# A change to a kernel

A Trainium2 kernel in Tile. Each change is traced through the code before it is run; then its result is given, and at the end why.

## The kernel

This version passes the check below. Parts that the changes do not touch are left out, as marked.

~~~python
import heapq
import itertools
import math
from contextlib import ExitStack
import concourse.bass as bass
import concourse.tile as tile
from concourse import mybir
from concourse._compat import with_exitstack
from concourse.masks import make_identity
F32 = mybir.dt.float32
F32R = mybir.dt.float32r
AF = mybir.ActivationFunctionType
ALU = mybir.AluOpType
AX = mybir.AxisListType
PSUM = bass.MemoryType.PSUM
DRAM = bass.MemoryType.DRAM
P = 128
T = 512
GROUP = 8
HEADS = 8
D = 32
QUAD = 4
KG = HEADS * D // P
EPS = 1e-5
def group_norm_scales(nc, small, psum_tile, stats, gmat, eps_t, out):
    KC = stats.shape[1]
    mv = [small.tile([P, 2], F32, name=f"gn_mv{k}") for k in range(KC)]
    e = [small.tile([P, 2], F32, name=f"gn_e{k}") for k in range(KC)]
    out += [small.tile([P, 2], F32, name=f"gn_sc{k}") for k in range(KC)]
# ... lines 30 to 32 left out
    ps = psum_tile()
# ... lines 34 to 42 left out
    ps = psum_tile()
    for k in range(KC):
        nc.tensor.matmul(ps[:, k : k + 1], lhsT=gmat, rhs=e[k][:, 1:2], start=True, stop=True)
    yield
    for k in range(KC):
        nc.scalar.activation(e[k][:, 0:1], ps[:, k : k + 1], AF.Ln, bias=eps_t)
        nc.scalar.activation(out[k][:, 1:2], e[k][:, 0:1], AF.Exp, scale=-0.5)
class Slots:
    def __init__(self):
        self.now = 0
        self.waiting = []
    def start(self, slot, gen):
        self.waiting.append([slot, gen])
    def run(self):
        for entry in list(self.waiting):
            if entry[0] <= self.now:
                try:
                    entry[0] = self.now + (next(entry[1]) or 1)
                except StopIteration:
                    self.waiting.remove(entry)
        self.now += 1
class Ring:
    def __init__(self, pool, shape, name, bufs, dtype=F32, free=False):
        self.make = lambda: pool.tile(shape, dtype, name=name, tag=name, bufs=bufs)
        self.bufs, self.free = bufs, free
        self.asked = 0
        self.given = []
class Buf:
    def __init__(self, ring=None, parts=1, tile=None):
        self.ring, self.parts, self.tile = ring, parts, tile
        self.left, self.free, self.given = 0, 0.0, False
    def __getitem__(self, part):
        return (self, part)
class Plan:
    HANDOVER = 0.2
    TABLE = 1.3
    TABLES = {"exp": "natural_log_exp_and_others", "gelu": "gelu_and_others", "silu": "silu_and_others"}
    class Task:
        pass
    def __init__(self, nc):
        self.nc = nc
        self.tasks = []
        self.writer, self.readers = {}, {}
    @staticmethod
    def keys(items):
        for item in items:
            if isinstance(item, Buf):
                for part in range(item.parts):
                    yield item, part
            else:
                yield item
    def add(self, engine, due, cost, emit, reads=(), writes=(), tables=(), lands=0.0):
        if engine == "SP" and due < 32:
            cost = min(cost, 0.8)
        task = Plan.Task()
        task.engine, task.due, task.cost, task.emit = engine, due, cost, emit
        task.tables, task.lands, task.at = tables, lands, len(self.tasks)
        deps = set()
        reads, writes = list(self.keys(reads)), list(self.keys(writes))
        for key in reads:
            deps.add(self.writer.get(key))
        for key in writes:
            deps.add(self.writer.get(key))
            deps.update(self.readers.get(key, ()))
        for key in reads:
            self.readers.setdefault(key, []).append(task)
        for key in writes:
            self.writer[key], self.readers[key] = task, []
        deps -= {None, task}
        task.deps, task.behind = len(deps), []
        task.ready, task.start = 0.0, None
        for dep in deps:
            dep.behind.append(task)
        task.bufs = list({id(b): b for b, _ in reads + writes}.values())
        for buf in task.bufs:
            if buf.ring and not buf.left:
                buf.turn = buf.ring.asked
                buf.ring.asked += 1
            buf.left += 1
        self.tasks.append(task)
    def room(self, task, now):
        for buf in task.bufs:
            ring = buf.ring
            if not ring or buf.given:
                continue
            if not ring.free and len(ring.given) < buf.turn:
                return False
            if len(ring.given) >= ring.bufs:
                old = ring.given[-ring.bufs]
                if old.left or old.free > now:
                    return False
        return True
    def order(self):
        waiting = {}
        for task in self.tasks:
            waiting.setdefault(task.engine, [])
            if not task.deps:
                waiting[task.engine].append(task)
        free = dict.fromkeys(waiting, 0.0)
        times, now = [0.0], 0.0
        table = None
        out = []
        dues = sorted(self.tasks, key=lambda task: task.due)
        oldest = 0
        while len(out) < len(self.tasks):
            now = heapq.heappop(times)
            while times and times[0] <= now:
                heapq.heappop(times)
            for engine, tasks in waiting.items():
                if free[engine] > now:
                    continue
                while dues[oldest].start is not None and oldest + 1 < len(dues):
                    oldest += 1
                best = None
                for task in tasks:
                    if task.ready <= now and task.due <= dues[oldest].due + HORIZON:
                        rank = (task.due + (SWITCH if task.tables and table not in task.tables else 0), task.at)
                        if (best is None or rank < best[0]) and self.room(task, now):
                            best = rank, task
                if best is None:
# ... lines 163 to 167 left out
                end = now + task.cost
                if task.tables and table not in task.tables:
                    table = task.table = task.tables[0]
                    end += self.TABLE
                task.start = now
                free[engine] = end
                done = end + task.lands
                heapq.heappush(times, end)
                heapq.heappush(times, now)
                task.new = [buf for buf in task.bufs if buf.ring and not buf.given]
                for buf in task.new:
                    buf.ring.given.append(buf)
                    buf.given = True
                for buf in task.bufs:
                    buf.left -= 1
                    buf.free = max(buf.free, done + self.HANDOVER)
                    if not buf.left:
                        heapq.heappush(times, buf.free)
                for other in task.behind:
                    other.deps -= 1
                    other.ready = max(other.ready, done + (0 if other.engine == engine else self.HANDOVER))
                    if not other.deps:
                        waiting[other.engine].append(other)
                        heapq.heappush(times, other.ready)
        return out
    def issue(self):
        for task in self.order():
            if task.table:
                self.nc.scalar.preload_act_table_set(self.TABLES[task.table])
            for buf in task.new:
                buf.tile = buf.ring.make()
            task.emit()
SWITCH = 6
HORIZON = 24
QKV = 16
@with_exitstack
def mamba_stage(ctx, tc, xs, stats_out, consts, w, outs, scratch):
    nc = tc.nc
    ident, gmat, lnmat, eps_t = consts
    IMAGES = len(xs)
    C, L = xs[0].shape
    KC = C // P
    NT = L // T
    DI = w["conv_w"].shape[0]
    KD = DI // P
    R = w["W_dtT"].shape[0]
    NP = w["W_xpT"].shape[1]
    N = (NP - R) // 2
    HID = w["W1T"].shape[1]
    KH = HID // P
    TAPS = w["conv_w"].shape[2]
    HALO = TAPS - 1
    NQ = N // QUAD
    PQ = P // QUAD
    LOW = 64
    NS = LOW + NP
    sc = ctx.enter_context(tc.tile_pool(name="l0r", bufs=2))
    wp = ctx.enter_context(tc.tile_pool(name="l0w", bufs=1))
    sb = ctx.enter_context(tc.tile_pool(name="l0s", bufs=2))
    dr = ctx.enter_context(tc.tile_pool(name="l0d", bufs=2, space=DRAM))
    ps = ctx.enter_context(tc.tile_pool(name="l0ps", bufs=2, space=PSUM))
    def ring(name, bufs, n=1, pool=None, rows=P, dtype=F32, free=False):
        return Ring(pool or sb, [rows, T] if n == 1 else [rows, n, T], name, bufs, dtype, free)
    mm = ring("mm", 3, pool=ps, free=True)
    r_yn = ring("yn", 3, KC)
    r_u, r_z = ring("u", KD + 1, pool=sc), ring("z", KD, pool=sc)
    r_xm = Ring(sc, [P, HALO + T], "xm", 3)
    r_tmp = ring("tmp", 3, pool=sc, free=True)
    r_lw, r_dt = ring("lw", 2, pool=sc), ring("dt", 2, pool=sc)
    r_dtr, r_dtur = ring("dt_rep", 4, 2, pool=sc), ring("dtu_rep", 4, 2, pool=sc)
    r_b, r_c = ring("b", NQ, pool=sc), ring("c", NQ, pool=sc)
    r_da0, r_da1 = ring("da0", 3, pool=sc), ring("da1", 2, pool=ps)
    r_bn, r_dbu1 = ring("bn", 2, pool=ps), ring("dbu1", 3, pool=sc)
    r_h, r_y = ring("h", 5, 2, pool=sc), ring("y", 1, pool=ps)
    r_proj, r_bc = ring("proj", 2), ring("bc", 1, rows=NP, pool=sc)
    r_hid, r_xb = ring("hid", 1, KH), ring("x_back", 1, KC)
    r_gn = Ring(sb, [P, 8], "gn", 2)
    plan = Plan(nc)
    add = plan.add
    def image_tile(x, t):
        return x.rearrange("(k p) l -> p k l", p=P)[:, :, bass.ts(t, T)]
    stats_in = [wp.tile([P, KC, NT, nc.vector.BN_STATS_DIM], F32, name=f"stats_in{b}") for b in range(IMAGES)]
    stats_bufs = [Buf(parts=KC * NT, tile=s) for s in stats_in + stats_out]
    def first(b, t, due):
        xt = Buf(r_h)
        load = lambda: nc.sync.dma_start(xt.tile, image_tile(xs[b], t))
        stats = lambda k: nc.vector.bn_stats(stats_in[b][:, k, t, :], xt.tile[:, k, :])
        if b == 0:
            xt.tile = r_h.make()
            load()
            for k in range(KC):
                stats(k)
            return
        add("SP", due, 0.8, load, [], [xt], lands=3.0)
        for k in range(KC):
            add("DVE", due, 0.7, lambda k=k: stats(k), [xt], [stats_bufs[b][k * NT + t]])
    with tc.manual_schedule():
        for t in range(NT):
            first(0, t, 0)
        first_yn = Buf(r_yn, KC)
        first_yn.tile, first_yn.given = r_yn.make(), True
        r_yn.given.append(first_yn)
        nc.sync.dma_start(first_yn.tile, image_tile(xs[0], 0))
    def load_rows(name, src, k):
        t = wp.tile([P, k, src.shape[1]], F32, name=name)
        nc.sync.dma_start(t, src.rearrange("(k p) f -> p k f", p=P))
        return t
    def load_vec(name, src, k):
        t = wp.tile([P, k], F32, name=name)
        nc.sync.dma_start(t, src.rearrange("(k p) -> p k", p=P))
        return t
    gamma = load_vec("gamma", w["gamma"], KC)
    beta = load_vec("beta", w["beta"], KC)
    conv_w = wp.tile([P, KD, TAPS], F32, name="conv_w")
# ... lines 282 to 286 left out
    neg_a = wp.tile([P, KD, QUAD, NQ], F32, name="neg_a")
    nc.sync.dma_start(neg_a, w["A_log"].rearrange("p (k j q) -> p k j q", k=KD, j=QUAD))
    w_dt32 = r_yn.make()[:R, 0, :]
    nc.sync.dma_start(w_dt32, w["W_dtT"])
# ... lines 291 to 295 left out
    sum4 = wp.tile([P, PQ], F32, name="sum4")
# ... lines 297 to 301 left out
    diag_d = wp.tile([P, KD, P], F32, name="diag_d")
    for k in range(KD):
        nc.vector.tensor_scalar_mul(diag_d[:, k, :], perm, d_vec[:, k : k + 1])
    taps = wp.tile([P, KD, TAPS, P], F32, name="taps")
# ... lines 306 to 308 left out
    w_dt = wp.tile([NS, 2, DI], F32R, name="w_dt")
    nc.gpsimd.memset(w_dt.bitcast(F32), 0.0)
    pick = wp.tile([NS, NQ, P], F32R, name="pick")
    for row in (0, LOW):
        rows = slice(row, row + R)
        nc.vector.tensor_copy(w_dt[rows, 0, :], w_dt32)
        nc.vector.tensor_sub(w_dt[rows, 1, :], w_dt32, w_dt[rows, 0, :].bitcast(F32))
    nc.vector.tensor_copy(pick.rearrange("r q p -> r (q p)"), pick32)
    projs = [wp.tile([NS, T], F32R, name=f"proj{i}") for i in range(2)]
    for t in projs:
        nc.gpsimd.memset(t.bitcast(F32), 0.0)
    r_proj.make = itertools.cycle(projs).__next__
    w_out, w_1, w_2 = (
        wp.tile([P, k, C if name != "w_1" else HID], F32, name=name)
# ... lines 323 to 325 left out
    def load_late():
        nc.sync.dma_start(b_qkv, w["qkv_b"].rearrange("(k p) -> p k", p=P))
        for tile_, name in ((w_out, "W_outT"), (w_1, "W1T"), (w_2, "W2T")):
            nc.sync.dma_start(tile_, w[name].rearrange("(k p) f -> p k f", p=P))
    state = wp.tile([P, IMAGES, KD, QUAD, NQ], F32, name="state")
    nc.vector.memset(state, 0.0)
    halo = wp.tile([P, IMAGES, KD, HALO], F32, name="halo")
# ... lines 333 to 335 left out
    scales = wp.tile([P, IMAGES + 1, KC, 2], F32, name="scales")
    scales_buf = Buf(parts=(IMAGES + 1) * KC, tile=scales)
    stored = [Buf() for _ in range(IMAGES * NT)]
    b_qkv = wp.tile([P, 3 * KC], F32, name="b_qkv")
    def matmul(out, pairs):
        for i, (lhsT, rhs) in enumerate(pairs):
            nc.tensor.matmul(out, lhsT=lhsT, rhs=rhs, start=(i == 0), stop=(i == len(pairs) - 1))
    def group_norm(b, k, due):
# ... lines 344 to 346 left out
        def aggregate():
            nc.vector.bn_aggr(s.tile[:, 0:2], (stats_in + stats_out)[b][:, k, :, :].rearrange("p a s -> p (a s)"))
        def spread():
            nc.vector.tensor_copy(s.tile[:, 2:3], p1.tile[:, 0:1])
            nc.vector.tensor_sub(s.tile[:, 3:4], s.tile[:, 0:1], s.tile[:, 2:3])
            nc.vector.scalar_tensor_tensor(
                s.tile[:, 4:5], s.tile[:, 3:4], s.tile[:, 3:4], s.tile[:, 1:2], ALU.mult, ALU.add
            )
        def root():
            nc.scalar.activation(s.tile[:, 5:6], p2.tile[:, 0:1], AF.Ln, bias=eps_t)
            nc.scalar.activation(scales[:, b, k, 1:2], s.tile[:, 5:6], AF.Exp, scale=-0.5)
        def shift():
            nc.vector.scalar_tensor_tensor(
                scales[:, b, k, 0:1], s.tile[:, 2:3], -1.0, scales[:, b, k, 1:2], ALU.mult, ALU.mult
            )
        add("DVE", due, 0.4, aggregate, [stats_bufs[b][k * NT + t] for t in range(NT)], [s])
        add("PE", due, 0.4, lambda: matmul(p1.tile[:, 0:1], [(gmat, s.tile[:, 0:1])]), [s], [p1])
        add("DVE", due, 0.6, spread, [p1], [s])
        add("PE", due, 0.4, lambda: matmul(p2.tile[:, 0:1], [(gmat, s.tile[:, 4:5])]), [s], [p2])
        add("ACT", due, 0.6, root, [p2], [s, out], ("exp",))
        add("DVE", due, 0.2, shift, [s], [out])
    class Tile:
        pass
    tiles = [Tile() for _ in range(IMAGES * NT)]
    STEPS = KD * NQ * 2
    def front(i):
        b, t = divmod(i, NT)
        d = tiles[i]
        due = i * STEPS
        yn = d.yn = Buf(r_yn, KC) if i else first_yn
        def norm(k):
            y = yn.tile[:, k, :]
            nc.scalar.activation(y, y, AF.Identity, bias=scales[:, b, k, 0:1], scale=scales[:, b, k, 1:2])
        if i:
            add("SP", due - 46, 1.7, lambda: nc.sync.dma_start(yn.tile, image_tile(xs[b], t)), [], [yn], lands=3.3)
        for k in range(KC):
            add("ACT", due - 41, 0.75, lambda k=k: norm(k), [yn[k], scales_buf[b * KC + k]], [yn[k]])
        mean = Buf(mm)
        add("PE", due - 40, 1.8, lambda: matmul(mean.tile, [(lnmat, yn.tile[:, k, :]) for k in range(KC)]), [yn], [mean])
        sq = [Buf(r_tmp) for _ in range(KC)]
        var = Buf(mm)
        for k in range(KC):
            def centre(k=k):
                nc.vector.tensor_sub(yn.tile[:, k, :], yn.tile[:, k, :], mean.tile)
            add("DVE", due - 39, 0.7, centre, [mean], [yn[k]])
            square = lambda k=k: nc.scalar.activation(sq[k].tile, yn.tile[:, k, :], AF.Square)
            add("ACT", due - 38, 0.65, square, [yn[k]], [sq[k], var] if k == 0 else [sq[k]])
        def rstd():
            nc.scalar.activation(var.tile, var.tile, AF.Ln, bias=eps_t)
            nc.scalar.activation(var.tile, var.tile, AF.Exp, scale=-0.5)
        add("PE", due - 37, 1.9, lambda: matmul(var.tile, [(lnmat, s.tile) for s in sq]), sq, [var])
        add("ACT", due - 36, 1.25, rstd, [], [var], ("exp",))
        for k in range(KC):
            def scale(k=k):
                y = yn.tile[:, k, :]
                nc.vector.scalar_tensor_tensor(y, y, gamma[:, k : k + 1], var.tile, ALU.mult, ALU.mult)
            def shift(k=k):
                y = yn.tile[:, k, :]
                nc.scalar.activation(y, y, AF.Identity, bias=beta[:, k : k + 1])
            add("DVE", due - 35, 0.75, scale, [var], [yn[k]])
            add("ACT", due - 34, 0.75, shift, [], [yn[k]])
        d.u = [Buf(r_u) for _ in range(KD)]
        for k in range(KD):
            conv(d, b, k, due - 33 + 4 * k)
        pp, bc = Buf(mm), Buf(r_bc)
        proj = d.proj = Buf(r_proj)
        d.bc = Buf(parts=1)
        def project():
            matmul(pp.tile[:NP, :], [(w_xp[:, k, :], d.u[k].tile) for k in range(KD)])
        def halves():
            nc.vector.tensor_sub(proj.tile[LOW:NS, :], pp.tile[:NP, :], proj.tile[:NP, :].bitcast(F32))
        def store_bc():
            d.bc.tile = dr.tile([2 * N, T], F32, name="bc_dram")
            nc.sync.dma_start(d.bc.tile, bc.tile[R:NP, :])
        add("PE", due - 14, 3.6, project, d.u, [pp, proj, bc])
        add("ACT", due - 13, 0.6, lambda: nc.scalar.copy(proj.tile[:NP, :], pp.tile[:NP, :]), [pp], [proj])
        add("ACT", due - 13, 0.6, lambda: nc.scalar.copy(bc.tile, pp.tile[:NP, :]), [pp], [bc])
        add("SP", due - 12, 0.4, store_bc, [bc], [d.bc], lands=1.6)
        add("DVE", due - 12, 0.7, halves, [pp, proj], [proj])
        d.dt, d.dtu = [None] * KD, [None] * KD
        for k in range(KD):
            softplus(d, k, due - 12 + 3 * k + (4 if k else 0))
    def conv(d, b, k, due):
        px, pc, xm = Buf(mm), Buf(mm), Buf(r_xm, 2)
        h = halo_buf[b * KD + k]
        def project():
            matmul(px.tile, [(w_in[:, c, bass.ts(k, P)], d.yn.tile[:, c, :]) for c in range(KC)])
        def convolve():
            matmul(pc.tile, [(taps[:, k, j, :], xm.tile[:, j : j + T]) for j in range(TAPS)])
        def silu():
            nc.scalar.activation(d.u[k].tile, pc.tile, AF.Silu, bias=conv_b[:, k : k + 1])
        add("PE", due, 1.8, project, [d.yn], [px, xm])
        add("POOL", due, 0.2, lambda: nc.gpsimd.tensor_copy(xm.tile[:, 0:HALO], halo[:, b, k, :]), [h], [xm[0]])
        add("ACT", due + 1, 0.6, lambda: nc.scalar.copy(xm.tile[:, HALO:], px.tile), [px], [xm[1]])
        add("POOL", due + 2, 0.2, lambda: nc.gpsimd.tensor_copy(halo[:, b, k, :], xm.tile[:, T:]), [xm], [h])
        add("PE", due + 2, 3.6, convolve, [xm], [pc, d.u[k]])
        add("ACT", due + 4, 0.6, silu, [pc], [d.u[k]], ("silu",))
    def softplus(d, k, due):
        pd, dt, lw, w1 = Buf(mm), Buf(r_dt), Buf(r_lw), Buf(r_tmp)
        bias = b_dt[:, k : k + 1]
        d.dt[k], d.dtu[k] = Buf(), Buf()
        def exps():
            nc.scalar.activation(dt.tile, pd.tile, AF.Relu, bias=bias)
            nc.scalar.activation(pd.tile, pd.tile, AF.Abs, bias=bias)
            nc.scalar.activation(pd.tile, pd.tile, AF.Exp, scale=-1.0)
        def logs():
            nc.scalar.activation(lw.tile, pd.tile, AF.Ln, bias=1.0)
            nc.scalar.activation(w1.tile, pd.tile, AF.Identity, bias=1.0)
        def rest():
            nc.vector.scalar_tensor_tensor(w1.tile, w1.tile, -1.0, pd.tile, ALU.add, ALU.subtract)
        def store(buf, src, name):
            buf.tile = dr.tile([P, T], F32, name=name, bufs=2 * KD)
            nc.sync.dma_start(buf.tile, src.tile)
        add("PE", due, 0.8, lambda: matmul(pd.tile, [(w_dt[:, i, bass.ts(k, P)], d.proj.tile) for i in range(2)]), [d.proj], [pd, dt, lw])
        add("ACT", due + 1, 1.95, exps, [], [pd, dt], ("exp",))
        add("ACT", due + 1, 1.2, logs, [pd], [lw, w1], ("exp",))
        add("DVE", due + 2, 0.7, rest, [pd], [w1])
        add("POOL", due + 3, 1.27, lambda: nc.gpsimd.tensor_sub(lw.tile, lw.tile, w1.tile), [w1], [lw])
        add("POOL", due + 3, 1.27, lambda: nc.gpsimd.tensor_add(dt.tile, dt.tile, lw.tile), [lw], [dt])
        add("SP", due + 3.5, 0.9, lambda: store(d.dt[k], dt, "dt_dram"), [dt], [d.dt[k]], lands=2.0)
        add("POOL", due + 3.5, 1.27, lambda: nc.gpsimd.tensor_mul(lw.tile, dt.tile, d.u[k].tile), [dt, d.u[k]], [lw])
        add("SP", due + 4, 0.9, lambda: store(d.dtu[k], lw, "dtu_dram"), [lw], [d.dtu[k]], lands=2.0)
    def gate(d, k, due):
        pz, z = Buf(mm), Buf(r_z)
        d.z.append(z)
        def project():
            matmul(pz.tile, [(w_in[:, c, bass.ds(DI + k * P, P)], d.yn.tile[:, c, :]) for c in range(KC)])
        add("PE", due, 1.8, project, [d.yn], [pz, z])
        add("ACT", due + 1, 0.6, lambda: nc.scalar.activation(z.tile, pz.tile, AF.Silu), [pz], [z], ("silu",))
    def back(i):
        b, t = divmod(i, NT)
        d = tiles[i]
        due = (i + 1) * STEPS + 3
        yn = d.yn
        for m in range(KC):
            po = Buf(mm)
            def project(k, po=po, m=m):
                nc.tensor.matmul(
                    po.tile, lhsT=w_out[:, k, bass.ts(m, P)], rhs=d.z[k].tile, start=(k == 0), stop=(k == KD - 1)
                )
            for k in range(0, KD, 2):
                reads = d.z if k == 0 else d.z[k : k + 2]
                add("PE", due + 2 * m, 1.9, lambda k=k, project=project: (project(k), project(k + 1)), reads, [po])
            add(
                "DVE",
                due + 2 * m + 1,
                0.7,
# ... lines 494 to 498 left out
        xt = Buf(r_xb, KC)
        add("SP", due + 6, 1.7, lambda: nc.sync.dma_start(xt.tile, image_tile(xs[b], t)), [], [xt], lands=3.3)
        for f in range(KH):
            ph = Buf(mm)
            def up(f=f, ph=ph):
                matmul(ph.tile, [(w_1[:, c, bass.ts(f, P)], yn.tile[:, c, :]) for c in range(KC)])
            def gelu(f=f, ph=ph):
                nc.scalar.activation(hid.tile[:, f, :], ph.tile, AF.Gelu, bias=b_1[:, f : f + 1])
            add("PE", due + 5 + 1.5 * f, 1.9, up, [yn], [ph, hid if f == 0 else hid[f]])
            add("ACT", due + 6 + 1.5 * f, 0.7, gelu, [ph], [hid[f]], ("gelu",))
        for m in range(KC):
            acc = Buf(mm)
            def down(f, acc=acc, m=m):
                if f == 0:
                    nc.tensor.matmul(acc.tile, lhsT=ident, rhs=yn.tile[:, m, :], start=True, stop=False)
                for f in (f, f + 1):
                    nc.tensor.matmul(
                        acc.tile, lhsT=w_2[:, f, bass.ts(m, P)], rhs=hid.tile[:, f, :], start=False, stop=(f == KH - 1)
                    )
            for f in range(0, KH, 2):
                reads = [hid, yn[m]] if f == 0 else [hid[f], hid[f + 1]]
                add("PE", due + 19 + 4 * m + f / 2, 2.7 if f == 0 else 1.8, lambda f=f, down=down: down(f), reads, [acc])
            def end(m=m, acc=acc):
                x = xt.tile[:, m, :]
                nc.vector.scalar_tensor_tensor(x, acc.tile, b_2[:, m : m + 1], x, ALU.add, ALU.add)
                nc.vector.bn_stats(stats_out[b][:, m, t, :], x)
            add("DVE", due + 24 + 4 * m, 1.45, end, [acc], [xt[m], stats_bufs[IMAGES + b][m * NT + t]])
        store = lambda: nc.sync.dma_start(image_tile(outs[b], t), xt.tile)
        add("SP", due + 29, 1.7, store, [xt], [stored[b * NT + t]], lands=3.3)
    def qkv(b, t, due):
        hid = Buf(r_hid, KH)
        halves = [hid[5], hid[6]]
        def flat(a, n):
            return hid.tile[:, a : a + n, :].rearrange("p a t -> p (a t)")
        def weights(c, at, n):
            return flat(0, 3)[:, c * 3 * C + at : c * 3 * C + at + n]
        def load_weights(c):
            nc.sync.dma_start(weights(c, 0, 3 * C), w["qkv_wT"][c * P : (c + 1) * P, :])
        def load():
            nc.sync.dma_start(hid.tile[:, 3:5, :], image_tile(outs[b], t))
        def norm(k):
            x = hid.tile[:, 3 + k, :]
            sc = scales[:, IMAGES + b, k, :]
            nc.scalar.activation(x, x, AF.Identity, bias=sc[:, 0:1], scale=sc[:, 1:2])
        add("SP", due, 1.7, load, [stored[b * NT + t]], [hid], lands=3.3)
        for c in range(KC):
            w_parts = [hid[0]] if c == 0 else [hid[1], hid[2]]
            add("SP", due + 1 + c, 1.3, lambda c=c: load_weights(c), [], w_parts, lands=3.0)
        for k in range(KC):
            add("ACT", due + 2, 0.75, lambda k=k: norm(k), [hid[3 + k], scales_buf[(IMAGES + b) * KC + k]], [hid[3 + k]])
        for n, (i, m) in enumerate(((1, 0), (1, 1), (0, 0), (0, 1))):
            pm = Buf(mm)
            def project(i=i, m=m, pm=pm):
                matmul(pm.tile, [(weights(c, i * C + m * P, P), hid.tile[:, 3 + c, :]) for c in range(KC)])
            def high(i=i, m=m, pm=pm):
                bias = b_qkv[:, i * KC + m : i * KC + m + 1]
                nc.scalar.activation(hid.tile[:, 5, :].bitcast(F32R), pm.tile, AF.Identity, bias=bias)
            def low(i=i, m=m, pm=pm):
                bias = b_qkv[:, i * KC + m : i * KC + m + 1]
                nc.vector.scalar_tensor_tensor(
                    hid.tile[:, 6, :].bitcast(F32R), pm.tile, bias, hid.tile[:, 5, :], ALU.add, ALU.subtract
                )
            def store(i=i, m=m):
                nc.sync.dma_start(
                    scratch.qk[b * KG + m, i, t].rearrange("s c h t -> (c h) s t"), hid.tile[:, 5:7, :]
                )
            at = due + 3 + 2.2 * n
            add("PE", at, 1.8, project, [hid[k] for k in range(5)], [pm, *halves])
            add("ACT", at + 0.5, 0.7, high, [pm], [hid[5]])
            add("DVE", at + 1, 0.7, low, [pm, hid[5]], [hid[6]])
            add("SP", at + 1.5, 1.7, store, halves, [], lands=3.3)
        for j in range(0, T // P, 2):
            pv = Buf(mm)
            def project(j=j, pv=pv):
                for n in range(2):
                    rows = bass.ts(j + n, P)
                    matmul(pv.tile[:, bass.ts(n, C)], [(hid.tile[:, 3 + c, rows], weights(c, 2 * C, C)) for c in range(KC)])
            def store(j=j):
                for g in range(KG):
                    cs = t * (T // P) + j
                    nc.sync.dma_start(
                        scratch.v[b * KG + g, :, cs : cs + 2, :],
                        hid.tile[:, 7, :].rearrange("p (n g c) -> p g n c", n=2, g=KG)[:, g],
                    )
            at = due + 4 + 2.2 * j
            add("PE", at, 1.8, project, [hid[k] for k in range(5)], [pv, hid[7]])
            add("ACT", at + 0.5, 0.7, lambda pv=pv: nc.scalar.copy(hid.tile[:, 7, :], pv.tile), [pv], [hid[7]])
            add("SP", at + 1, 1.0, store, [hid[7]], [], lands=2.5)
    class Step:
        pass
    steps = {}
    def where(g):
        i, r = divmod(g, STEPS)
        k, r = divmod(r, NQ * 2)
        return i, k, r // 2, r % 2 * 2
    def pooled(g):
        return g % 4 != 3
    def load_rep(g, name, src, ring_):
        i, k, _, quarter = where(g)
        rep = Buf(ring_, 2)
        def load():
            rows = src.tile.rearrange("(c j) t -> c (j t)", j=QUAD)[:, quarter * T : (quarter + 2) * T]
            nc.sync.dma_start(rep.tile, rows.unsqueeze(1).to_broadcast([PQ, QUAD, 2 * T]))
        add("SP", g - 7, 1.7, load, [src], [rep], lands=3.3)
        return rep
    def load_row(g, ring_, at):
        i, _, qd, _ = where(g)
        row = Buf(ring_)
        def load():
            src = tiles[i].bc.tile[at + qd * QUAD : at + (qd + 1) * QUAD, :]
            nc.sync.dma_start(row.tile, src.partition_broadcast(PQ))
        add("SP", g - 5, 0.9, load, [tiles[i].bc], [row], lands=3.0)
        return row
    def step(g):
        i, k, qd, quarter = where(g)
        b = i // NT
        d = tiles[i]
        s = steps[g] = Step()
        if qd == 0:
            d.dtu_rep[quarter] = load_rep(g, "dtu_rep", d.dtu[k], r_dtur)
            d.dt_rep[quarter] = load_rep(g, "dt_rep", d.dt[k], r_dtr)
        if k == 0 and quarter == 0:
            d.b.append(load_row(g, r_b, 0))
            d.c.append(load_row(g, r_c, N))
        dt, dtu, rows_b, rows_c = d.dt_rep[quarter], d.dtu_rep[quarter], d.b[qd], d.c[qd]
        states = [((b * KD + k) * QUAD + quarter + j) * NQ + qd for j in range(2)]
        da = [Buf(r_da0), Buf(r_da1)]
        bn, dbu1 = Buf(r_bn), Buf(r_dbu1)
        h = s.h = Buf(r_h, 2)
        def decay(j):
            scale = neg_a[:, k, quarter + j, qd : qd + 1]
            nc.scalar.activation(da[j].tile, dt.tile[:, j, :], AF.Exp, scale=scale)
        def broadcast_b():
            matmul(bn.tile, [(pick[:, qd, :], d.proj.tile)])
        def times_b(engine, out, j, rows):
            engine.tensor_mul(out.tile, dtu.tile[:, j, :], rows.tile)
        def scan(j):
            dbu = dbu1 if j else bn
            initial = state[:, b, k, quarter + j, qd : qd + 1]
            nc.vector.tensor_tensor_scan(h.tile[:, j, :], da[j].tile, dbu.tile, initial, ALU.mult, ALU.add)
        def keep():
            nc.scalar.copy(state[:, b, k, quarter : quarter + 2, qd : qd + 1], h.tile[:, :, T - 1 : T])
        def times_c():
            nc.gpsimd.tensor_tensor(h.tile, h.tile, rows_c.tile.unsqueeze(1).to_broadcast([P, 2, T]), ALU.mult)
        for j in range(2):
            add("ACT", g - 6 + j, 0.71, lambda j=j: decay(j), [dt[j]], [da[j]], ("exp",))
        add("PE", g - 6, 0.4, broadcast_b, [d.proj], [bn])
        if pooled(g):
            add("POOL", g - 6, 1.27, lambda: times_b(nc.gpsimd, dbu1, 1, rows_b), [dtu[1], rows_b], [dbu1])
        else:
            add("DVE", g, 0.7, lambda: times_b(nc.vector, dbu1, 1, bn), [dtu[1], bn], [dbu1])
        add("DVE", g, 0.7, lambda: times_b(nc.vector, bn, 0, bn), [dtu[0]], [bn])
        for j, dbu in ((1, dbu1), (0, bn)):
            add("DVE", g, 1.27, lambda j=j: scan(j), [da[j], dbu, state_buf[states[j]]], [h[j]])
        add("ACT", g - 6, 0.25, keep, [h], [state_buf[at] for at in states])
        add("POOL", g - 4, 2.36, times_c, [rows_c], [h])
        if quarter == 0:
            return
        if qd == 0:
            d.y = Buf(r_y)
        y = d.y
        pair = [steps.pop(g - 1), steps.pop(g)]
        def add_up():
            if qd == 0:
                nc.tensor.matmul(y.tile, lhsT=diag_d[:, k, :], rhs=d.u[k].tile, start=True, stop=False)
            for j in range(QUAD):
                nc.tensor.matmul(
                    y.tile[j * PQ : (j + 1) * PQ, :],
                    lhsT=sum4,
                    rhs=pair[j // 2].h.tile[:, j % 2, :],
                    start=False,
                    stop=(qd == NQ - 1),
                )
        add("PE", g - 3, 1.9 if qd == 0 else 1.1, add_up, [s.h for s in pair] + ([d.u[k]] if qd == 0 else []), [y])
        if qd == NQ - 1:
            add("DVE", g + 2.5, 0.7, lambda: nc.vector.tensor_mul(d.z[k].tile, y.tile, d.z[k].tile), [y], [d.z[k]])
    for b in range(IMAGES):
        for t in range(NT if b else 0):
            first(b, t, -24)
    for b in range(IMAGES):
        for k in range(KC):
            group_norm(b, k, -12 if b else -48)
    add("SP", -20, 2.4, load_late, [], [late_buf], lands=12.0)
    front(0)
    for i, d in enumerate(tiles):
        d.z, d.b, d.c, d.dt_rep, d.dtu_rep = [], [], [], {}, {}
        if i + 1 < len(tiles):
            front(i + 1)
        for k in range(KD):
            gate(d, k, i * STEPS + 8 * k - 1)
            for g in range(NQ * 2):
                step(i * STEPS + k * NQ * 2 + g)
        back(i)
        t = i + 1 - NT
        if 0 <= t < NT:
            if t == 0:
                for k in range(KC):
                    group_norm(IMAGES, k, (i + 1) * STEPS + QKV - 1)
# ... lines 697 to 699 left out
class Scratch:
    def __init__(self, pool, groups, L):
        self.qk = pool.tile([groups, 2, L // T, 2, D, 4, T], F32, name="qk_dram")
        self.v = pool.tile([groups, P, L // P, P], F32, name="v_dram")
        self.x = pool.tile([groups, P, L], F32, name="x_dram")
    def image(self, b):
        return self.x[b * KG : (b + 1) * KG].rearrange("g c t -> (g c) t")
def load_stack(queue, dst, src, which):
    src = src.rearrange("s c h t -> s c (h t)")
    dst = dst.rearrange("p h t -> p (h t)").bitcast(F32)
    for i in range(2):
        if which:
            queue.dma_start(dst[2 * i * D : 2 * (i + 1) * D, :], src.rearrange("s c x -> (s c) x"))
        else:
            for j in range(2):
                queue.dma_start(dst[(2 * i + j) * D : (2 * i + j + 1) * D, :], src[i])
@with_exitstack
def attention(ctx, tc, stats, consts, w, outs, scratch, range_t):
    nc = tc.nc
    ident, gmat, _, eps_t = consts
    C, L = outs[0].shape
    KC = C // P
    NT = L // T
    NC = L // P
    SCALE = 1.0 / math.sqrt(D)
    p2 = ctx.enter_context(tc.tile_pool(name="l1p2", bufs=2))
    wp = ctx.enter_context(tc.tile_pool(name="l1w", bufs=1))
    ps_s = ctx.enter_context(tc.tile_pool(name="l1pss", bufs=3, space=PSUM))
    ps_2 = ctx.enter_context(tc.tile_pool(name="l1ps2", bufs=1, space=PSUM))
    ps_o = ctx.enter_context(tc.tile_pool(name="l1pso", bufs=1, space=PSUM))
    b_qkv = wp.tile([P, 3 * KC], F32, name="b_qkv")
    nc.sync.dma_start(b_qkv, w["qkv_b"].rearrange("(k p) -> p k", p=P))
    ones = wp.tile([P, D], F32, name="ones")
    nc.gpsimd.memset(ones, 1.0)
    v = wp.tile([P, NC, C], F32, name="v")
    kp = ctx.enter_context(tc.tile_pool(name="l1k", bufs=NT))
    ep = ctx.enter_context(tc.tile_pool(name="l1e", bufs=5))
    ec = ctx.enter_context(tc.tile_pool(name="l1c", bufs=2))
    p1 = ctx.enter_context(tc.tile_pool(name="l1p1", bufs=1))
    p3 = ctx.enter_context(tc.tile_pool(name="l1p3", bufs=2))
    kq = ctx.enter_context(tc.tile_pool(name="l1kq", bufs=1))
    w_qkv = wp.tile([P, KC, 3 * C], F32, name="w_qkv")
    gn = []
    side = Slots()
    def s_tile():
        return ps_s.tile([P, 2, T], F32, name="s", tag="s")
    def chunk():
        return ec.tile([P, 2, 2, T, 2], F32, name="chunk")
    FIRST = 3
    xn = {}
    def load_x(t):
        if t >= NT:
            return
        if t < 2:
            if t == 0:
                xn["q"] = p2.tile([P, 4, T], F32R, name="q").bitcast(F32)
            xn[t] = xn["q"][:, KC * t : KC * t + KC, :]
        else:
            xn[t] = ep.tile([P, KC, T], F32, name="e")
        nc.sync.dma_start(xn[t], scratch.image(1).rearrange("(k p) l -> p k l", p=P)[:, :, bass.ts(t, T)])
    def normalise(t):
        for c in range(KC):
            nc.vector.tensor_scalar(
                xn[t][:, c, :], xn[t][:, c, :], gn[c][:, 0:1], gn[c][:, 1:2], ALU.subtract, ALU.mult
            )
    def project(t, i):
# ... lines 766 to 818 left out
    def image(b):
        x, out = scratch.image(b), outs[b]
        keys, queries = {}, {}
        def load_keys(g, t, queue=nc.sync):
            k = keys[g, t] = (kq if g and t == 0 else kp).tile([P, 4, T], F32R, name="k")
            load_stack(queue, k, scratch.qk[b * KG + g, 1, t], 1)
        def load_queries(i, queue=nc.sync):
            if i < KG * NT:
                g, t = divmod(i, NT)
                q = queries[i] = p2.tile([P, 4, T], F32R, name="q")
                load_stack(queue, q, scratch.qk[b * KG + g, 0, t], 0)
        def load_prepared():
            def load_values(g, t, queue=nc.sync):
                cs = bass.ts(t, T // P)
                queue.dma_start(v[:, cs, g * P : (g + 1) * P], scratch.v[b * KG + g, :, cs, :])
# ... lines 834 to 844 left out
        S = KG * NT * NC
        SHARED = [c for c in range(8, NC) if c % 8 in (0, 2, 4, 5, 6)]
# ... lines 847 to 863 left out
        def exponentials(s, half):
            if half == 0 and s % NC < NC - 1:
                k = place(s % NC)
                first = s % NC == 0 or k == 1 and s % NC > 1
                todo[s].chunk = (todo.pop("chunk", None) or chunk()) if first else todo[s - 1].chunk
                e = todo[s].chunk[:, k // 2, :, :, k % 2]
            else:
                e = ep.tile([P, 2, T], F32, name="e")
            nc.scalar.activation(e, todo[s].s[half], AF.Exp, scale=SCALE)
            todo[s].e.append(e)
        def place(c):
            return c if c < 4 else 1 + (c - 4) % 3
        def sum_chunk(s, out):
            terms = todo[s].chunk.rearrange("p q h t k -> p (h t) q k")
            nc.vector.tensor_reduce(out, terms, AX.XY, ALU.add)
        def values(s):
            i, c = divmod(s, NC)
            g = i // NT
            if c == 0:
                tiles[i].po = ps_o.tile([P, T], F32, name="po")
# ... lines 884 to 891 left out
        def add_up(s):
# ... lines 893 to 895 left out
            if c == NC - 2:
                tile_.acc = p1.tile([P, 3, T], F32, name="acc_sb")
# ... lines 898 to 901 left out
            if c == 0:
                tile_.acc_p = p3.tile([P, 2, T], F32, name="acc_p")
# ... lines 904 to 908 left out
            elif c in SHARED:
                if c == SHARED[0]:
                    tile_.acc_2 = ps_2.tile([P, T], F32, name="acc_2", tag="a2")
# ... lines 912 to 917 left out
        def finish(i):
# ... lines 919 to 921 left out
            po = p1.tile([P, T], F32, name="po_sb")
# ... lines 923 to 926 left out
            res = p3.tile([P, T], F32, name="res")
            nc.sync.dma_start(res, x[g * P : (g + 1) * P, cols])
            yield 3
            ps = ps_2.tile([P, T], F32, name="sums_ps", tag="a2")
# ... lines 931 to 934 left out
            sums = p1.tile([P, T], F32, name="sums")
            nc.vector.tensor_copy(sums, ps)
            yield
            r = p1.tile([P, T], F32, name="r")
# ... lines 939 to 949 left out
        def run():
            s = 0
            while s <= S or b == 1 and side.waiting:
                i, c = divmod(s, NC)
                if s < S:
# ... lines 955 to 987 left out
    with tc.manual_schedule():
# ... lines 989 to 992 left out
        side.start(1, group_norm_scales(nc, wp, lambda: ps_2.tile([P, T], F32, name="gn_ps", tag="a2"), stats[1], gmat, eps_t, gn))
# ... lines 994 to 999 left out
def out_of_range(ctx, tc, range_t):
    nc = tc.nc
    pool = ctx.enter_context(tc.tile_pool(name="range", bufs=1))
    ps = ctx.enter_context(tc.tile_pool(name="range_ps", bufs=1, space=PSUM))
    all_rows = pool.tile([P, 1], F32, name="all_rows")
    nc.vector.memset(all_rows, 1.0)
    top = pool.tile([P, 2], F32, name="range_top")
    nc.vector.tensor_reduce(top, range_t, AX.X, ALU.max)
    bad = pool.tile([P, 2], F32, name="range_bad")
    nc.vector.tensor_scalar(bad, top, 1e25, None, ALU.is_gt)
    count = ps.tile([1, 2], F32, name="range_count")
    nc.tensor.matmul(count, lhsT=all_rows, rhs=bad, start=True, stop=True)
    flag = pool.tile([1, 1], F32, name="range_flag")
    nc.vector.tensor_reduce(flag, count, AX.X, ALU.max)
    nc.vector.tensor_scalar_min(flag, flag, 1.0)
    flag_i = pool.tile([1, 1], mybir.dt.int32, name="range_flag_i")
# ... lines 1016 to 1018 left out
def attention_any_range(ctx, tc, consts, w, out, scratch):
    nc = tc.nc
    ident = consts[0]
    groups, _, L = scratch.x.shape
    B, C, _ = out.shape
    NT = L // T
    NC = L // P
    SCALE = 1.0 / math.sqrt(D)
    out = out.rearrange("b (g c) t -> (b g) c t", c=P)
    p1 = ctx.enter_context(tc.tile_pool(name="g1", bufs=1))
    p2 = ctx.enter_context(tc.tile_pool(name="g2", bufs=2))
    ps = ctx.enter_context(tc.tile_pool(name="gps", bufs=2, space=PSUM))
    bv = p1.tile([P, B, KG], F32, name="g_bv")
    for b in range(B):
        nc.sync.dma_start(bv[:, b, :], w["qkv_b"][2 * C : 3 * C].rearrange("(g c) -> c g", c=P))
    ones = p1.tile([P, D], F32, name="g_ones")
    nc.vector.memset(ones, 1.0)
    with tc.For_i(0, groups, 1) as g:
        k = p1.tile([P, NT, 4, T], F32R, name="g_k")
        for t in range(NT):
            load_stack(nc.sync, k[:, t], scratch.qk[bass.ds(g, 1), 1, t].rearrange("o s c h t -> (o s) c h t"), 1)
        v = p1.tile([P, NC, P], F32, name="g_v")
        nc.sync.dma_start(v, scratch.v[bass.ds(g, 1)].rearrange("o p s c -> (o p) s c"))
        bias = p1.tile([P, 1], F32, name="g_bias")
        nc.vector.tensor_copy(bias, bv.rearrange("p b g -> p (b g)")[:, bass.ds(g, 1)])
        with tc.For_i(0, NT, 1) as t:
            q = p1.tile([P, 4, T], F32R, name="g_q")
            load_stack(nc.sync, q, scratch.qk[bass.ds(g, 1), 0, bass.ds(t, 1)].rearrange("o n s c h t -> (o n s) c h t"), 0)
            o = p1.tile([P, T], F32, name="g_o")
            x = p1.tile([P, T], F32, name="g_x")
            nc.sync.dma_start(x, scratch.x[bass.ds(g, 1), :, bass.ds(t * T, T)].rearrange("o c t -> (o c) t"))
            for h in range(4):
                def logits(c):
                    s = ps.tile([P, T], F32, name="g_s")
                    nc.tensor.matmul(s, lhsT=k[:, c * P // T, h, c * P % T : c * P % T + P], rhs=q[:, h, :], start=True, stop=True)
                    return s
                top = p1.tile([P, T], F32, name="g_top")
# ... lines 1056 to 1058 left out
                high = ps.tile([P, T], F32, name="g_high")
                for i in range(T // P):
                    tr = ps.tile([P, P], F32, name="g_tr")
                    nc.tensor.transpose(tr, top[:, bass.ts(i, P)], ident)
                    col = p2.tile([P, 1], F32, name="g_col")
                    nc.vector.tensor_reduce(col, tr, AX.X, ALU.max)
                    wide = p2.tile([P, P], F32, name="g_wide")
# ... lines 1066 to 1068 left out
                po = ps.tile([2 * D, T], F32, name="g_po", bufs=1)
                for c in range(NC):
                    e = p2.tile([P, T], F32, name="g_e")
# ... lines 1072 to 1077 left out
                r = p2.tile([D, T], F32, name="g_r")
# ... lines 1079 to 1083 left out
def conv_preact_kernel(ctx: ExitStack, tc: tile.TileContext, x: bass.AP, w: dict, out: bass.AP):
    nc = tc.nc
    B, C, L = x.shape
    KC = C // P
    NT = L // T
    const = ctx.enter_context(tc.tile_pool(name="const", bufs=1))
    ident = const.tile([P, P], F32, name="ident")
    make_identity(nc, ident)
    gmat = const.tile([P, P], F32, name="gmat")
    nc.sync.dma_start(gmat, w["group_mean"])
    lnmat = const.tile([P, P], F32, name="lnmat")
    nc.vector.memset(lnmat, 1.0 / C)
    eps_t = const.tile([P, 1], F32, name="eps_t")
    nc.vector.memset(eps_t, EPS)
    consts = (ident, gmat, lnmat, eps_t)
    scratch = Scratch(ctx.enter_context(tc.tile_pool(name="scratch", bufs=1, space=DRAM)), B * KG, L)
    range_t = const.tile([P, 2, B * KG * NT], F32, name="range_t")
    stats1 = [const.tile([P, KC, NT, nc.vector.BN_STATS_DIM], F32, name=f"stats1{b}") for b in range(B)]
# ... lines 1102 to 1106 left out
def kernel(**inputs):
# ... lines 1108 to 1110 left out
    given = {n: np.asarray(a) for n, a in inputs.items()}
    B, C, H, W = given["x"].shape
# ... lines 1113 to 1139 left out
    aps = {
        n: nc.dram_tensor(f"in_{n}", a.shape, mybir.dt.from_np(a.dtype), kind="ExternalInput").ap()
        for n, a in arrays.items()
    }
    out = nc.dram_tensor("out", (B, C, H * W), F32, kind="ExternalOutput").ap()
# ... lines 1145 to 1149 left out
~~~

## The check

Each version is built for the chip and then run in the instruction-level simulator with its race detector on. The run must end, and the outputs must be finite and agree with the reference within bounds. A version can fail by a data race, a semaphore race, a deadlock, NaN or inf, wrong values, a read of memory that it has not written, or a refusal by the build. The simulator fills memory that was never written with NaN and refuses most reads of bytes that still belong to an earlier tile. Tile gives a tile its slot at its first write; tiles of one tag take their slots in the order in which the code first writes them, while other ready work may be reordered; a deadlock over slots is found when the kernel is built.

## Change 1, to the kernel above

~~~diff
--- before.py
+++ after.py
@@ -121,14 +121,16 @@
             buf.left += 1
         self.tasks.append(task)
     def room(self, task, now):
+        taken = {}
         for buf in task.bufs:
             ring = buf.ring
             if not ring or buf.given:
                 continue
-            if not ring.free and len(ring.given) < buf.turn:
+            n = taken[ring] = taken.get(ring, -1) + 1
+            if not ring.free and len(ring.given) + n < buf.turn:
                 return False
-            if len(ring.given) >= ring.bufs:
-                old = ring.given[-ring.bufs]
+            if len(ring.given) + n >= ring.bufs:
+                old = ring.given[n - ring.bufs]
                 if old.left or old.free > now:
                     return False
         return True
@@ -234,10 +236,10 @@
     r_xm = Ring(sc, [P, HALO + T], "xm", 3)
     r_tmp = ring("tmp", 3, pool=sc, free=True)
     r_lw, r_dt = ring("lw", 2, pool=sc), ring("dt", 2, pool=sc)
-    r_dtr, r_dtur = ring("dt_rep", 4, 2, pool=sc), ring("dtu_rep", 4, 2, pool=sc)
+    r_dtr, r_dtur = ring("dt_rep", 4, 2, pool=sc), ring("dtu_rep", 2, QUAD, pool=sc)
     r_b, r_c = ring("b", NQ, pool=sc), ring("c", NQ, pool=sc)
     r_da0, r_da1 = ring("da0", 3, pool=sc), ring("da1", 2, pool=ps)
-    r_bn, r_dbu1 = ring("bn", 2, pool=ps), ring("dbu1", 3, pool=sc)
+    r_bn, r_dbu1 = ring("bn", 2, pool=ps), ring("dbu1", 2, 2, pool=sc)
     r_h, r_y = ring("h", 5, 2, pool=sc), ring("y", 1, pool=ps)
     r_proj, r_bc = ring("proj", 2), ring("bc", 1, rows=NP, pool=sc)
     r_hid, r_xb = ring("hid", 1, KH), ring("x_back", 1, KC)
@@ -436,9 +438,9 @@
         def silu():
             nc.scalar.activation(d.u[k].tile, pc.tile, AF.Silu, bias=conv_b[:, k : k + 1])
         add("PE", due, 1.8, project, [d.yn], [px, xm])
-        add("POOL", due, 0.2, lambda: nc.gpsimd.tensor_copy(xm.tile[:, 0:HALO], halo[:, b, k, :]), [h], [xm[0]])
+        add("ACT", due, 0.25, lambda: nc.scalar.copy(xm.tile[:, 0:HALO], halo[:, b, k, :]), [h], [xm[0]])
         add("ACT", due + 1, 0.6, lambda: nc.scalar.copy(xm.tile[:, HALO:], px.tile), [px], [xm[1]])
-        add("POOL", due + 2, 0.2, lambda: nc.gpsimd.tensor_copy(halo[:, b, k, :], xm.tile[:, T:]), [xm], [h])
+        add("ACT", due + 2, 0.25, lambda: nc.scalar.copy(halo[:, b, k, :], xm.tile[:, T:]), [xm], [h])
         add("PE", due + 2, 3.6, convolve, [xm], [pc, d.u[k]])
         add("ACT", due + 4, 0.6, silu, [pc], [d.u[k]], ("silu",))
     def softplus(d, k, due):
@@ -591,16 +593,14 @@
         i, r = divmod(g, STEPS)
         k, r = divmod(r, NQ * 2)
         return i, k, r // 2, r % 2 * 2
-    def pooled(g):
-        return g % 4 != 3
-    def load_rep(g, name, src, ring_):
-        i, k, _, quarter = where(g)
-        rep = Buf(ring_, 2)
+    def pooled(pair):
+        return pair * 11 % 16 < 11
+    def load_rep(g, src, rep, at):
+        quarter = where(g)[3]
         def load():
             rows = src.tile.rearrange("(c j) t -> c (j t)", j=QUAD)[:, quarter * T : (quarter + 2) * T]
-            nc.sync.dma_start(rep.tile, rows.unsqueeze(1).to_broadcast([PQ, QUAD, 2 * T]))
-        add("SP", g - 7, 1.7, load, [src], [rep], lands=3.3)
-        return rep
+            nc.sync.dma_start(rep.tile[:, at : at + 2, :], rows.unsqueeze(1).to_broadcast([PQ, QUAD, 2 * T]))
+        add("SP", g - 7, 1.7, load, [src], [rep[at], rep[at + 1]], lands=3.3)
     def load_row(g, ring_, at):
         i, _, qd, _ = where(g)
         row = Buf(ring_)
@@ -615,27 +615,37 @@
         d = tiles[i]
         s = steps[g] = Step()
         if qd == 0:
-            d.dtu_rep[quarter] = load_rep(g, "dtu_rep", d.dtu[k], r_dtur)
-            d.dt_rep[quarter] = load_rep(g, "dt_rep", d.dt[k], r_dtr)
+            if quarter == 0:
+                d.dtu_rep = Buf(r_dtur, QUAD)
+            load_rep(g, d.dtu[k], d.dtu_rep, quarter)
+            d.dt_rep[quarter] = Buf(r_dtr, 2)
+            load_rep(g, d.dt[k], d.dt_rep[quarter], 0)
         if k == 0 and quarter == 0:
             d.b.append(load_row(g, r_b, 0))
             d.c.append(load_row(g, r_c, N))
-        dt, dtu, rows_b, rows_c = d.dt_rep[quarter], d.dtu_rep[quarter], d.b[qd], d.c[qd]
+        dt, dtu, rows_b, rows_c = d.dt_rep[quarter], d.dtu_rep, d.b[qd], d.c[qd]
         states = [((b * KD + k) * QUAD + quarter + j) * NQ + qd for j in range(2)]
         da = [Buf(r_da0), Buf(r_da1)]
-        bn, dbu1 = Buf(r_bn), Buf(r_dbu1)
+        bn = Buf(r_bn)
+        if quarter == 0:
+            d.dbu1 = Buf(r_dbu1, 2)
+        dbu1 = d.dbu1
         h = s.h = Buf(r_h, 2)
         def decay(j):
             scale = neg_a[:, k, quarter + j, qd : qd + 1]
             nc.scalar.activation(da[j].tile, dt.tile[:, j, :], AF.Exp, scale=scale)
         def broadcast_b():
             matmul(bn.tile, [(pick[:, qd, :], d.proj.tile)])
-        def times_b(engine, out, j, rows):
-            engine.tensor_mul(out.tile, dtu.tile[:, j, :], rows.tile)
+        def times_b(j):
+            out = dbu1.tile[:, quarter // 2, :] if j else bn.tile
+            nc.vector.tensor_mul(out, dtu.tile[:, quarter + j, :], bn.tile)
+        def both_times_b():
+            odd = dtu.tile.rearrange("p (q j) t -> p j q t", j=2)[:, 1]
+            nc.gpsimd.tensor_tensor(dbu1.tile, odd, rows_b.tile.unsqueeze(1).to_broadcast([P, 2, T]), ALU.mult)
         def scan(j):
-            dbu = dbu1 if j else bn
+            dbu = dbu1.tile[:, quarter // 2, :] if j else bn.tile
             initial = state[:, b, k, quarter + j, qd : qd + 1]
-            nc.vector.tensor_tensor_scan(h.tile[:, j, :], da[j].tile, dbu.tile, initial, ALU.mult, ALU.add)
+            nc.vector.tensor_tensor_scan(h.tile[:, j, :], da[j].tile, dbu, initial, ALU.mult, ALU.add)
         def keep():
             nc.scalar.copy(state[:, b, k, quarter : quarter + 2, qd : qd + 1], h.tile[:, :, T - 1 : T])
         def times_c():
@@ -643,12 +653,12 @@
         for j in range(2):
             add("ACT", g - 6 + j, 0.71, lambda j=j: decay(j), [dt[j]], [da[j]], ("exp",))
         add("PE", g - 6, 0.4, broadcast_b, [d.proj], [bn])
-        if pooled(g):
-            add("POOL", g - 6, 1.27, lambda: times_b(nc.gpsimd, dbu1, 1, rows_b), [dtu[1], rows_b], [dbu1])
-        else:
-            add("DVE", g, 0.7, lambda: times_b(nc.vector, dbu1, 1, bn), [dtu[1], bn], [dbu1])
-        add("DVE", g, 0.7, lambda: times_b(nc.vector, bn, 0, bn), [dtu[0]], [bn])
-        for j, dbu in ((1, dbu1), (0, bn)):
+        if not pooled(g // 2):
+            add("DVE", g, 0.7, lambda: times_b(1), [dtu[quarter + 1], bn], [dbu1[quarter // 2]])
+        elif quarter == 0:
+            add("POOL", g - 6, 2.36, both_times_b, [dtu[1], dtu[3], rows_b], [dbu1])
+        add("DVE", g, 0.7, lambda: times_b(0), [dtu[quarter]], [bn])
+        for j, dbu in ((1, dbu1[quarter // 2]), (0, bn)):
             add("DVE", g, 1.27, lambda j=j: scan(j), [da[j], dbu, state_buf[states[j]]], [h[j]])
         add("ACT", g - 6, 0.25, keep, [h], [state_buf[at] for at in states])
         add("POOL", g - 4, 2.36, times_c, [rows_c], [h])
@@ -681,7 +691,7 @@
     add("SP", -20, 2.4, load_late, [], [late_buf], lands=12.0)
     front(0)
     for i, d in enumerate(tiles):
-        d.z, d.b, d.c, d.dt_rep, d.dtu_rep = [], [], [], {}, {}
+        d.z, d.b, d.c, d.dt_rep = [], [], [], {}
         if i + 1 < len(tiles):
             front(i + 1)
         for k in range(KD):
~~~

### Trace

1. The hunks, in order.
- `Plan.room`: a per-ring counter `taken`; the index into `ring.given` becomes `n - ring.bufs`. Planner only.
- Rings: `dtu_rep` goes from 4 buffers of `[P, 2, T]` to 2 of `[P, 4, T]`. `dbu1` goes from 3 of `[P, T]` to 2 of `[P, 2, T]`. Both are in SBUF pool `l0r`.
- `conv`: the two halo copies move from POOL to ACT.
- `pooled(pair)` replaces `pooled(g)`; `load_rep` takes a buffer and an offset `at`, and writes parts `at` and `at + 1`.
- `step`: one `d.dtu_rep` per `k` and one `d.dbu1` per pair. `times_b(j)` is on DVE, and `both_times_b` is on POOL for both quarters.
- Task list: a DVE product for each step of an unpooled pair, or one POOL product at quarter 0 of a pooled pair. Scans read `dbu1[quarter // 2]`.
- The tile loop no longer sets `dtu_rep` to a dict.

2. `room`. For the first new buffer of a ring n is 0, and the tests reduce to the old ones: `len(ring.given) < buf.turn` and `ring.given[-ring.bufs]`. For a second new buffer of the same ring n is 1. With bufs = 3 the test needs `len(given) >= 2` and reads `given[-2]`, the buffer whose slot the second one takes. The index exists. Would n reach `bufs`? The printed task lists bring at most new buffers of different rings together, such as `[px, xm]`, `[pc, d.u[k]]` and `[pp, proj, bc]`. For those n is 0. Closed by those lists.

3. Space. With T = 512 in fp32, one `[P, T]` block is 2048 bytes per partition. `dtu_rep` was 4 * 2 * 2048 = 16384 and is 2 * 4 * 2048 = 16384. `dbu1` was 3 * 2048 = 6144 and is 2 * 2 * 2048 = 8192. The growth is 2048 bytes. The total needs shapes such as DI, N and HID that are not printed, so it cannot be formed.

4. Halo copies. `nc.scalar.copy(xm.tile[:, 0:HALO], halo[:, b, k, :])` reads SBUF and writes SBUF, which ScalarE may do. The task reads `h` and writes `xm[0]`. `px, xm` is still first touched by the `project` task, so the turn of `xm` is unchanged. The copy back reads all of `xm`, so it follows both writers in the plan, and writes `h`. It is now on the same engine as the copy of `px.tile`; Tile still sees the overlap of `xm.tile` and `halo` accesses and produces the waits. Closed by `[xm], [h]` and the tile accesses themselves.

5. `load_rep` shapes. The destination `rep.tile[:, at : at + 2, :]` is 128 partitions by 2 * 512 contiguous elements. The source is `[PQ, QUAD, 2 * T]` = 32 * 4 rows of 1024. The counts agree. For `dt_rep`, `at` is 0 in a buffer of two blocks. For `dtu_rep`, `at` is 0 or 2 in a buffer of four. No index leaves its tile. `Buf(r_dtur, QUAD)` has parts 0 to 3.

6. `both_times_b` operands. `dtu.tile.rearrange("p (q j) t -> p j q t", j=2)[:, 1]` picks q = 0, 1 with j = 1, hence blocks 1 and 3. It has shape `[P, 2, T]`. `rows_b` is broadcast to the same shape, and the output is `dbu1.tile`, also `[P, 2, T]`. All are in SBUF, so GpSimd may touch them. The product therefore reads block 3 of `dtu_rep` on every call.

7. Who writes block 3, and when relative to this read? `where(g)` gives `r // 2` as `qd` and `r % 2 * 2` as `quarter`. For g = 0: i = 0, k = 0, qd = 0, quarter = 0. For g = 1: qd = 0, quarter = 2.
In `step(0)`, `d.dtu_rep = Buf(r_dtur, QUAD)` is made and `load_rep(g, d.dtu[k], d.dtu_rep, quarter)` runs with quarter = 0. Its task writes `[rep[at], rep[at + 1]]`, parts 0 and 1. Nothing in `step(0)` writes parts 2 and 3.
The load of parts 2 and 3 comes from `step(1)`, through the same line with quarter = 2.

8. Is pair 0 pooled? `pooled(0)` is `0 * 11 % 16 < 11`, that is 0 < 11, true. This holds whatever NQ and KD are. In `step(0)` the first branch is skipped and `elif quarter == 0` adds `both_times_b` with reads `[dtu[1], dtu[3], rows_b]`.

9. Could the planner still put the quarter 2 load first? `Plan.add` computes dependencies when a task is added: `deps.add(self.writer.get(key))`. For part 3 of this new buffer `self.writer` has no entry, so the result is None and is dropped by `deps -= {None, task}`. The POOL task then goes into `self.readers` for part 3.
When `step(1)` adds its load with a write of part 3, `deps.update(self.readers.get(key, ()))` adds the POOL task as a predecessor. The load has to come after the product. `order()` puts a task into `waiting` only once its count of `deps` reaches zero, and `issue()` emits in that order. No tie-break or `due` can reverse this pair.

10. What does the product read then? `buf.tile = buf.ring.make()` gives the first `dtu_rep` tile with its first task, the load of blocks 0 and 1. Nothing else writes this tile before `both_times_b`. Block 3, `tile[:, 3, :]`, 512 fp32 values on each of 128 partitions, is read with no write of that tile behind it. Tile can order only against accesses already emitted; the later load is a write after read.

11. Does any other path fill block 3? The ring's `make` is a plain `pool.tile`, and no memset of `dtu_rep` is added. The tile's slot comes from `l0r`, fresh at the first use. The product would go into `dbu1` block 1, which `scan(1)` of step 1 consumes. On later uses of the two slots, block 3 would hold bytes of an earlier `dtu_rep` tile, which the check refuses.

12. Other pairs. If NQ were 4, each `k` begins at a pair that is a multiple of 4. Pair 4 gives 44 % 16 = 12, unpooled; pair 8 gives 8 and pair 12 gives 4, both pooled. The fault would return there. At qd >= 1 both loads have been added already, so part 3 has a writer and those products are ordered.

13. The unpooled branch. `times_b(1)` at quarter q reads `dtu[quarter + 1]` and `bn`, and writes `dbu1[quarter // 2]`. The loads of that quarter precede it. DVE has one PSUM input, `bn.tile`, and one SBUF input. `times_b(0)` then overwrites `bn` in place after the odd product, since its write key waits for the reader of `bn`. Closed by `[dtu[quarter]], [bn]`.

14. Weighing. The `room` change, the ACT copies and the DVE branch close; the space total stays open with 2 KiB of growth. The read of `dtu_rep` block 3 at g = 0 is certain on every schedule, because the planner itself forces the load behind it. The forecast is a read of bytes that this tile has never been given.

Verdict before the run: it reads memory that it has not written, or goes out of bounds (chance of passing: 3 in 100).

### Result

The version read memory that it had not written, or went out of bounds.

~~~text
RuntimeError: Attempt to read data for sbuf tensor dtu_rep_472 (id: 97) accessed memory that's partially uninitialized
~~~

## Trying a fix

Steps 7 to 11 found it: `dtu_rep_472` (id 97) is the tile, and "partially uninitialized" are the blocks 1 and 3 that `both_times_b` reads, of which block 3 is unwritten. The repair must add the quarter 2 load before that product; doing so in `step` at quarter 0 keeps the fused product.

~~~diff
--- before.py
+++ after.py
@@ -618,5 +618,6 @@
             if quarter == 0:
                 d.dtu_rep = Buf(r_dtur, QUAD)
-            load_rep(g, d.dtu[k], d.dtu_rep, quarter)
+                for at in (0, 2):
+                    load_rep(g + at // 2, d.dtu[k], d.dtu_rep, at)
             d.dt_rep[quarter] = Buf(r_dtr, 2)
             load_rep(g, d.dt[k], d.dt_rep[quarter], 0)
~~~

Both loads now have entries in `self.writer` before `both_times_b` is added, so parts 1 and 3 become its predecessors. `where(g + 1)[3]` is 2, which keeps the source slice, destination and `due` of the second load. The order in which the rings are asked is unchanged, and no space is added. The build reached simulation, so the total fits. What remains is a planner stall with two `dtu_rep` buffers or a race the first fault hid; both look unlikely. Chance of passing: 88 in 100.

The patched version passed the check.

The run confirms that the first fault is gone and that no second one lay behind it in this check; the patched version was not run on a chip. The patch cures the fault: both `dtu_rep` loads are now writers that the product depends on. The fused POOL product is kept, and its wait for both loads is what it needs. The passing run does not prove any other hunk alone. The printed lines show no other place to mend.

## Why change 1 failed

The deciding rule is in the code: `Plan.add` takes dependencies only from tasks already added, so a load added after its reader becomes a write after read. Before the change each product for the odd block read `dtu[1]` of the buffer of its own quarter. `load_rep` had added that buffer's load earlier in the same step at `qd == 0`, and in the earlier `qd == 0` step otherwise.

A chip would be harmed too (not run): the product would use leftover SBUF bytes, and those values feed the scan of the odd block and the carried `state`.

The trace in hindsight. Steps 7 to 10 decided it, and they hold. Step 12 is conditional on NQ being 4, which is not printed; its remainders 12, 8 and 4 recount correctly. Its claim that the fault returns, and the claim in step 11 about an earlier tile's bytes, stay not run, since the message reports one read. Step 3's space total was left open; the failing run already got as far as execution, and the patched version keeps the same rings, so the 2048 bytes fit.

To carry over. When one product is widened to cover two steps of a planner that derives dependencies in the order of `add` calls, check that the loads of every block it reads are added before it, including those that used to belong to the later step.
